# A change to a kernel

A Trainium2 kernel in raw Bass. Each change is traced through the code before it is run; then its result is given, and at the end why.

## The inputs

From the reference program:

~~~python
kernel_name = 'mk_sandwich_d1_jaxref_r8_1efdc5'
~~~

The reference program's inputs, by name, type and shape:

~~~text
L0_attn_in_sequence_bwc: float32 [2, 2048, 128]
L0_attn_projection_1nck: float32 [1, 16, 128, 8]
L0_attn_halves: float32 [16, 28]
L0_attn_diagonals_nk: float32 [16, 8]
L0_attn_mixer_w: float32 [128, 128]
L0_attn_mixer_b: float32 [128]
L0_ffn_gate_w: float32 [8, 128]
L0_ffn_beta: float32 [8]
L0_ffn_gate_proj_w: float32 [8, 128, 256]
L0_ffn_up_proj_w: float32 [8, 128, 256]
L0_ffn_down_proj_w: float32 [8, 256, 128]
L0_ffn_shared_gate_w: float32 [1, 128, 256]
L0_ffn_shared_up_w: float32 [1, 128, 256]
L0_ffn_shared_down_w: float32 [1, 256, 128]
~~~

## The kernel

This version passes the check below. Parts that the changes do not touch are left out, as marked.

~~~python
from contextlib import ExitStack
import concourse.bass as bass
from concourse import mybir
F32 = mybir.dt.float32
F32R = mybir.dt.float32r
BF16 = mybir.dt.bfloat16
I32 = mybir.dt.int32
U32 = mybir.dt.uint32
ALU = mybir.AluOpType
ACT = mybir.ActivationFunctionType
AX = mybir.AxisListType
P = 128
G = 4
EPS = 1e-5
TOPK = 2
def build_sandwich(nc, x, proj, halves, diag, mixer_w, mixer_b, gate_w, beta,
                   wg, wu, wd, sg, su, sd, out):
    B, W, C = x.shape
    H, K = diag.shape
    E, _, M = wg.shape
    MC = M // P
    TPB = W // P
    QS = TPB // G
    STEPS = B * QS
    TILES = B * TPB
    T = B * W
    assert C == P and H * K == P and B == 2 and TOPK * M == 4 * P and STEPS == E
    REGION = T + P
    XN, W0, W1, DEST, ID, PS = 0, P, P + 1, P + 2, P + 3, P + 4
    SENT_ROW = P + 4
    ROW = 2 * P + 4
    ALL_ROWS = E * REGION
    UNROLL = 12
    FIRST = (T + (E - 1) * (P - 1)) // P
    SECOND = FIRST
    SLOTS = FIRST + SECOND
    EARLY = 5
    LATE = FIRST - UNROLL
    assert (EARLY * G * P - E * (P - 1)) // P >= UNROLL
    NOWHERE = ALL_ROWS + P
    SENT = 16 * G
    RING = 24
    GROUPS = -(-SLOTS // UNROLL)
    x_v = x.rearrange("b (p j) c -> p b j c", p=P)
    out_v = out.rearrange("b (p j) c -> p b j c", p=P)
    with ExitStack() as ctx:
        def sb(name, shape, dt=F32):
            return ctx.enter_context(nc.sbuf_tensor(name, shape, dt))
        def sem(name):
            return ctx.enter_context(nc.semaphore(name))
        low_d = nc.dram_tensor("lower_rows", [ALL_ROWS + P, SENT_ROW], F32).ap()
        high_d = nc.dram_tensor("higher_rows", [ALL_ROWS + P, ROW], F32).ap()
        res_d = nc.dram_tensor("token_results", [T, C], F32).ap()
        res_v = res_d.rearrange("(p t) c -> p t c", p=P)
        X = sb("X", [P, B, TPB, C])
        xnT = sb("xnT", [P, B, TPB * P])
        x1 = sb("x1", [P, B, TPB, C])
        DIRECT = STEPS - 2
# ... lines 59 to 86 left out
        WT = sb("WT", [P, P])
# ... lines 88 to 96 left out
        LT = sb("LT", [P, P])
# ... lines 98 to 110 left out
        shift1 = sb("shift1", [P, STEPS, G])
        sumsq = [sb(f"sumsq{u}", [P, G]) for u in range(2)]
        vpe = [sb(f"vpe_{u}", [P, 2, G]) for u in range(2)]
        rstd = [sb(f"rstd_{u}", [P, 2, G]) for u in range(2)]
        st3 = [sb(f"st3_{u}", [P, G, 6]) for u in range(2)]
        mv3 = [sb(f"mv3_{u}", [P, G, 2]) for u in range(2)]
        src = [sb(f"src{u}", [P, G, SENT_ROW]) for u in range(STEPS)]
        slot = [sb(f"slot{u}", [P, G], U32) for u in range(STEPS)]
# ... lines 119 to 162 left out
        COPIES = 6
        AHEAD = 4
        BEHIND = 3
# ... lines 166 to 173 left out
        bank = [ctx.enter_context(nc.psum_tensor(f"bank{i}", [P, 512], F32)) for i in range(8)]
# ... lines 175 to 190 left out
        slot_ps = [bank[n] for n in (1, 3, 4, 5, 6, 7, 0, 2)]
        z_ps = bank + bank[0:1]
        x_in = [sem(f"x_in{n}") for n in range(STEPS)]
        attn_w_in = sem("attn_w_in")
# ... lines 195 to 232 left out
        xT_sb = sem("xT_sb")
        logits_mm = sem("logits_mm")
        lgb_done = sem("lgb_done")
        choose_c = sem("choose_c")
        mask_done = sem("mask_done")
        th_done = sem("th_done")
        prob_c = sem("prob_c")
        prefix_mm = sem("prefix_mm")
        place_c = sem("place_c")
        src_done = sem("src_done")
        rows_out = [sem(f"rows_out_{n}") for n in ("early", "late")]
        gu_mm = sem("gu_mm")
        silu_done = sem("silu_done")
        hid_done = sem("hid_done")
        ysh_mm = sem("ysh_mm")
        ysh_done = sem("ysh_done")
        down_c = sem("down_c")
        empty_out = sem("empty_out")
        pads_out = sem("pads_out")
        high_pads = sem("high_pads")
        tab_c = sem("tab_c")
        pad_ready = sem("pad_ready")
        row_table = sem("row_table")
        expert_table = sem("expert_table")
        early_c = sem("early_c")
        ids_done = sem("ids_done")
        early_tables = sem("early_tables")
        tab2_c = sem("tab2_c")
        second_tables = sem("second_tables")
        row_in = [sem(f"row_in{v}") for v in range(RING)]
        rowT_tr = sem("rowT_tr")
        xTr_done = sem("xTr_done")
        act_cur = sem("act_cur")
        dve_cur = sem("dve_cur")
        slot_mm = sem("slot_mm")
        slot_silu = sem("slot_silu")
        slot_hid = sem("slot_hid")
        y_mm = sem("y_mm")
        first_done = sem("first_done")
        first_landed = sem("first_landed")
        sum2_done = sem("sum2_done")
        store_out = [sem(f"store_out{v}") for v in range(RING)]
        y_in = [sem(f"y_in{n}") for n in range(STEPS)]
        units = [(n, 0, G) for n in range(STEPS - 1)] + [(STEPS - 1, 0, G // 2), (STEPS - 1, G // 2, G // 2)]
        UNITS = len(units)
        ROOT = 5
        root_done = sem("root_done")
        newton_c = sem("newton_c")
        z_mm = sem("z_mm")
        sumsq4_done = sem("sumsq4_done")
        ln4_c = sem("ln4_c")
        sum_done = sem("sum_done")
        out_sent = sem("out_sent")
        block = ctx.enter_context(nc.Block())
        def after(eng, s, value):
            if not isinstance(value, int) or value > 0:
                eng.wait_ge(s, value)
        def ring(r):
            return r % RING
        def uses(v):
            return len(range(v, SLOTS, RING))
        def group(j):
            return slice(j * UNROLL, min((j + 1) * UNROLL, SLOTS))
        def length(j):
            return min(UNROLL, SLOTS - j * UNROLL)
        def wait_tables(eng, j):
            if j == 0:
                eng.wait_ge(early_tables, 1)
            else:
                eng.wait_ge(expert_table, 1)
            if (j + 1) * UNROLL > FIRST:
                eng.wait_ge(second_tables, 1)
        def tiles(t, s):
            return t[:, s // QS, s % QS * G:(s % QS + 1) * G]
        def tile(t, s, i):
            return t[:, s // QS, s % QS * G + i, :]
        def bc(ap, axis, shape):
            return ap.unsqueeze(axis).to_broadcast(shape)
        @block.sync
        def _(sp):
            for s in range(QS):
                sp.dma_start(tiles(X, s), tiles(x_v, s)).then_inc(x_in[s], 16)
            sp.dma_start(Wc[:], proj[0].rearrange("n c k -> c n k")).then_inc(attn_w_in, 16)
            sp.dma_start(mix[:], mixer_w).then_inc(attn_w_in, 16)
            sp.dma_start(mixb[:], mixer_b.rearrange("(c a) -> c a", a=1), allow_slow_non_contiguous=True).then_inc(attn_w_in, 16)
            for s in range(QS, STEPS):
                sp.dma_start(tiles(X, s), tiles(x_v, s)).then_inc(x_in[s], 16)
            sp.dma_start(gw[:], gate_w).then_inc(router_w_in, 16)
            sp.dma_start(beta_bc[:], bc(beta, 0, [P, E])).then_inc(router_w_in, 16)
            sp.dma_start(gu_f[:, E, 0:M], sg[0]).then_inc(shared_in, 16)
            sp.dma_start(gu_f[:, E, M:2 * M], su[0]).then_inc(shared_in, 16)
            sp.dma_start(down[:, E, :, :], sd[0].rearrange("(a p) h -> p a h", p=P)).then_inc(shared_in, 16)
            sp.dma_start(gu_f[:, 0:E, 0:M], wg.rearrange("e h m -> h e m")).then_inc(gu_in, 16)
            sp.dma_start(gu_f[:, 0:E, M:2 * M], wu.rearrange("e h m -> h e m")).then_inc(gu_in, 16)
            for e in range(E):
                sp.dma_start(down[:, e, :, :], wd[e].rearrange("(a p) h -> p a h", p=P)).then_inc(down_in, 16)
            sp.wait_ge(route_consts, 1)
            sp.dma_start(low_d[ALL_ROWS:ALL_ROWS + P, :], empty_row[:, 0:SENT_ROW]).then_inc(empty_out, 16)
            sp.dma_start(high_d[ALL_ROWS:ALL_ROWS + P, :], empty_row[:]).then_inc(empty_out, 16)
            first_row = [sp.alloc_register(f"first_row{v}") for v in range(UNROLL)]
            def load(r):
                after(sp, store_out[ring(r)], r // RING * 16)
                row = sp.snap(first_row[r % UNROLL], min_val=0, max_val=ALL_ROWS)
                if r < FIRST:
                    sp.dma_start(rowt[ring(r)][:, 0:SENT_ROW], low_d[bass.ds(row, P), :]).then_inc(row_in[ring(r)], 16)
                else:
                    sp.dma_start(rowt[ring(r)][:, :], high_d[bass.ds(row, P), :]).then_inc(row_in[ring(r)], 16)
            sp.wait_ge(early_tables, 1)
# ... lines 341 to 371 left out
            for s in range(0, STEPS, 2):
                sp.dma_start(tiles(first_y, s), res_v[:, s * G:(s + 1) * G, :]).then_inc(y_in[s], 16)
            for n, (s, at, count) in enumerate(units):
                sp.wait_ge(sum_done, n + 1)
                sp.dma_start(tiles(out_v, s)[:, at:at + count], tiles(first_y, s)[:, at:at + count]).then_inc(out_sent, 16)
            sp.wait_ge(out_sent, 16 * UNITS)
        @block.gpsimd
        def _(gp):
            done = [0]
            def link(ins):
                done[0] += 1
                ins.then_inc(pool_chain, 1)
                gp.wait_ge(pool_chain, done[0])
            nc.gpsimd.memset(mhalf[:], -0.5)
            nc.gpsimd.memset(ucomp[:], 0.0).then_inc(zeroed, 1)
# ... lines 387 to 389 left out
            nc.gpsimd.memset(ones_row[:], 1.0)
            nc.gpsimd.tensor_scalar(lower[:], ident[0:2, 0:1], 1.0, None, ALU.subtract)
            nc.gpsimd.tensor_scalar(centre[:], ident[:], 1.0 / P, None, ALU.subtract).then_inc(consts, 1)
            link(nc.gpsimd.memset(headmask[:], 1.0))
            link(nc.gpsimd.affine_select(out=headmask[:], in_=headmask[:], compare_op=ALU.is_ge, fill=0.0,
# ... lines 395 to 413 left out
            def ln1(s):
                gp.wait_ge(mv1_done, s + 1)
                nc.gpsimd.tensor_scalar(nmean1[:, s, :], mv1[:, s, :, 0], -1.0, None, ALU.mult)
                gp.wait_ge(vpe1_done, s + 1)
                link(nc.gpsimd.tensor_tensor(rstd1[:, s, :], vpe1[:, s, :], mhalf[:, 0, :], ALU.pow))
                nc.gpsimd.tensor_tensor(shift1[:, s, :], nmean1[:, s, :], rstd1[:, s, :],
                                        ALU.mult).then_inc(ln1_done, 1)
            for s in range(QS):
                ln1(s)
            gp.wait_ge(metric_in, 16 * K)
            nc.gpsimd.tensor_tensor(ubig[:].rearrange("p (h k) -> p h k", h=H),
                                    bc(ucomp[:], 1, [P, H, K]), headmask[:], ALU.mult).then_inc(metric_ready, 1)
            link(nc.gpsimd.tensor_scalar(iddiag[:], ident[:], dcomp[:], None, ALU.mult))
            gp.wait_ge(metric_ready, 1)
            nc.gpsimd.tensor_tensor(udiag[:], ubig[:], iddiag[:], ALU.add).then_inc(metric_ready, 1)
            ln1(QS)
# ... lines 430 to 434 left out
            link(nc.gpsimd.affine_select(out=upto[:], in_=upto[:], compare_op=ALU.is_ge, fill=0.0,
                                         base=0, pattern=[[1, E], [-1, E]], channel_multiplier=0))
            nc.gpsimd.memset(eps_col[:], EPS)
            link(nc.gpsimd.memset(empty_row[:], 0.0))
            nc.gpsimd.memset(empty_row[:, DEST:ID + 1].bitcast(I32), NOWHERE).then_inc(route_consts, 1)
            ln1(QS + 1)
            def powers(i, lo=0, hi=2):
                u = i % 2
                if lo == 0:
                    gp.wait_ge(vpe3_done, i + 1)
                    after(gp, xt_done, (i - 1) * G)
                if hi == 2:
                    gp.wait_ge(vpe2_done, i + 2)
                    after(gp, x1_done, i * G)
                ins = nc.gpsimd.tensor_tensor(rstd[u][:, lo:hi, :], vpe[u][:, lo:hi, :], mhalf[:, lo:hi, :], ALU.pow)
                if lo == 0:
                    ins.then_inc(rstd3_done, 1)
                else:
                    ins.then_inc(rstd2_done, 1)
            def scatter(i):
                gp.wait_ge(src_done, i + 1)
                for n in range(G):
                    nc.gpsimd.indirect_dma_start(
                        low_d, bass.IndirectOffsetOnAxis(ap=slot[i][:, n:n + 1], axis=0),
                        src[i][:, n, :], None).then_inc(rows_out[i >= EARLY], 16)
            powers(-1, lo=1)
            ln1(QS + 2)
            powers(0, hi=1)
            powers(0, lo=1)
            ln1(QS + 3)
            for i in range(STEPS):
                if i + 1 < STEPS:
                    powers(i + 1, hi=2 if i + 2 < STEPS else 1)
                scatter(i)
            def landed(r):
                gp.wait_ge(store_out[ring(r)], 16 * (r // RING + 1))
                gp.sem_inc(first_landed, 1)
            for r in range(FIRST):
                gp.wait_ge(first_done, r + 1)
                nc.gpsimd.indirect_dma_start(
                    high_d, bass.IndirectOffsetOnAxis(ap=rowt[ring(r)][:, DEST:DEST + 1].bitcast(U32), axis=0),
                    rowt[ring(r)][:, :], None, bounds_check=ALL_ROWS - 1, oob_is_err=False
                ).then_inc(store_out[ring(r)], 16)
                if r >= 3:
                    landed(r - 3)
            for r in range(FIRST - 3, FIRST):
                landed(r)
            for r in range(FIRST, SLOTS):
                gp.wait_ge(sum2_done, r - FIRST + 1)
                nc.gpsimd.indirect_dma_start(
                    res_d, bass.IndirectOffsetOnAxis(ap=rowt[ring(r)][:, ID:ID + 1].bitcast(U32), axis=0),
                    rowt[ring(r)][:, PS:PS + P], None, bounds_check=T - 1, oob_is_err=False
                ).then_inc(store_out[ring(r)], 16)
            for n, (s, at, count) in enumerate(units[:ROOT]):
                u = n % 2
                after(gp, sum_done, n - 1)
                gp.wait_ge(sumsq4_done, n + 1)
                nc.gpsimd.tensor_scalar(vpe[u][:, 1, 0:count], sumsq[u][:, 0:count], 1.0 / P, EPS, ALU.mult,
                                        ALU.add).then_inc(ln4_c, 1)
                gp.wait_ge(ln4_c, 2 * n + 1)
                nc.gpsimd.tensor_tensor(rstd[u][:, 1, 0:count], vpe[u][:, 1, 0:count], mhalf[:, 0, 0:count],
                                        ALU.pow).then_inc(ln4_c, 1)
        @block.scalar
        def _(act):
            act.wait_ge(zeroed, 1)
            nc.scalar.activation(table_in[:], mhalf[:, 0, :], ACT.Silu)
            act.dma_start(dcomp[:], diag.rearrange("h (k a) -> (h k) a", a=1),
                          allow_slow_non_contiguous=True).then_inc(metric_in, 16)
            off = 0
            for k in range(K - 1):
                act.dma_start(ucomp[k:P:K, k + 1:K], halves[:, off:off + K - 1 - k],
                              allow_slow_non_contiguous=True).then_inc(metric_in, 16)
                off += K - 1 - k
            def normalise(s, first, last):
                if first == 0:
                    act.wait_ge(ln1_done, s + 1)
                    after(act, gram_tr, s - 3)
                for i in range(first, last):
                    nc.scalar.activation(xn[s % 4][:, i, :], tile(X, s, i), ACT.Identity, bias=shift1[:, s, i:i + 1],
                                         scale=rstd1[:, s, i:i + 1]).then_inc(xn_done, 1)
            def weight_copy(n, dst, of):
                act.wait_ge(prep_mm, n)
                nc.scalar.activation(dst[:], of, ACT.Copy).then_inc(prep_sb, 1)
            def gram_copy(b):
                act.wait_ge(gram_done, b + 1)
                nc.scalar.activation(S_sb[b][:], S_ps[b], ACT.Copy).then_inc(chain_sb[b], 1)
            def chain_copy(b, n, dst):
                act.wait_ge(chain_mm[b], n)
                nc.scalar.activation(dst[b][:], chain_ps[b], ACT.Copy).then_inc(chain_sb[b], 1)
            def LT_copy():
                act.wait_ge(LT_mm, 1)
                nc.scalar.activation(LT[:], LT_ps, ACT.Copy).then_inc(LT_sb, 1)
            def squares(i):
                act.wait_ge(attn_mm, i + 1)
                after(act, vpe2_done, i - 1)
                for n in range(G):
                    last = nc.scalar.activation(junk[i % 2][:, n, :], attn_ps[i][:, n * P:(n + 1) * P], ACT.Square,
                                                accum_out=sumsq[i % 2][:, n:n + 1])
                last.then_inc(sumsq_done, 1)
            def xT_copy(i):
                act.wait_ge(xT_tr, i + 1)
                after(act, gu_mm, (i - 1) * MC)
                nc.scalar.activation(xT[i % 2][:], xT_ps[:, :], ACT.Copy).then_inc(xT_sb, 1)
            def tanh(i):
                act.wait_ge(lgb_done, i + 1)
                after(act, prob_c, (i - 1) * 2)
                nc.scalar.activation(th[i % 2][:], lg_ps, ACT.Tanh, scale=0.5).then_inc(th_done, 1)
            def silu(i, a):
                act.wait_ge(gu_mm, i * MC + a + 1)
                after(act, hid_done, (i - 1) * MC + a + 1)
                nc.scalar.activation(silT[a][:], gate_ps[a][:, :], ACT.Silu).then_inc(silu_done, 1)
            def ysh_copy(i):
                act.wait_ge(ysh_mm, i + 1)
                nc.scalar.activation(yshT[:, i, :], ysh_ps[:, :], ACT.Copy).then_inc(ysh_done, 1)
            def centre_down(e, n):
                for a in range(MC):
                    last = nc.scalar.activation(down_junk[:, a, :], down[:, e, a, :], ACT.Copy, scale=-1.0 / C,
                                                accum_out=down_nmean[:, e, a:a + 1])
                last.then_inc(down_c, 1)
                act.wait_ge(down_c, 2 * n + 1)
                for a in range(MC):
                    last = nc.scalar.activation(down[:, e, a, :], down[:, e, a, :], ACT.Identity,
                                                bias=down_nmean[:, e, a:a + 1])
                last.then_inc(down_c, 1)
# ... lines 559 to 598 left out
                centre_down(i, i + 1)
            for i in range(STEPS - 2, STEPS):
                for a in range(MC):
                    silu(i, a)
            def row_copy(r):
                act.wait_ge(rowT_tr, r + 1)
                after(act, slot_mm, r - 5)
                nc.scalar.activation(xTr[r % 6][:], slot_ps[r % 8][:, 0:P], ACT.Copy).then_inc(xTr_done, 1)
            gate_of = [act.alloc_register(f"gate_of{v}") for v in range(UNROLL)]
            def gate_experts(j):
                wait_tables(act, j)
                act.reg_load(gate_of[0:length(j)], exp_i[0:1, group(j)])
            def weight_copy_of(r):
                at = 0
                e = act.snap(gate_of[r % UNROLL], min_val=0, max_val=E - 1)
                nc.scalar.activation(wcur[r % COPIES][:, at:at + M],
                                     gu_f[:, bass.ds(e, 1), at:at + M].rearrange("p a m -> p (a m)"),
                                     ACT.Copy).then_inc(act_cur, 1)
            def routed(r):
                if r < SLOTS:
                    act.wait_ge(slot_mm, r + 1)
                    after(act, slot_hid, r - 3)
                    nc.scalar.activation(sgate[r % 4], slot_ps[r % 8][:, 0:M], ACT.Silu).then_inc(slot_silu, 1)
                if r + BEHIND < SLOTS:
                    row_copy(r + BEHIND)
                if r + AHEAD < SLOTS:
                    if (r + AHEAD) % UNROLL == 0:
                        gate_experts((r + AHEAD) // UNROLL)
                    weight_copy_of(r + AHEAD)
            act.wait_ge(gu_in, 32)
            gate_experts(0)
            for r in range(AHEAD):
                weight_copy_of(r)
            for r in range(BEHIND):
                row_copy(r)
            ysh_copy(DIRECT - 1)
            for r in range(SLOTS):
                routed(r)
            for v in range(RING):
                act.wait_ge(store_out[v], 16 * uses(v))
            for s in range(1, STEPS, 2):
                act.dma_start(tiles(first_y, s), res_v[:, s * G:(s + 1) * G, :]).then_inc(y_in[s], 16)
            act.wait_ge(route_consts, 1)
            nc.scalar.activation(table_in[:, 0:1], eps_col[:], ACT.Sqrt, scale=1.0)
            for n, (s, at, count) in enumerate(units):
                u = n % 2
                act.wait_ge(z_mm, n + 1)
                after(act, ln4_c, min(n - 1, ROOT) * 2)
                if n >= ROOT + 2:
                    act.wait_ge(newton_c, (n - 1 - ROOT) * 4)
                for i in range(count):
                    last = nc.scalar.activation(junk[u][:, i, :], z_ps[n][:, i * P:(i + 1) * P], ACT.Square,
                                                accum_out=sumsq[u][:, i:i + 1])
                last.then_inc(sumsq4_done, 1)
                if n >= ROOT:
                    act.wait_ge(sumsq4_done, n + 1)
                    nc.scalar.activation(root[u][:, 0:count], sumsq[u][:, 0:count], ACT.Sqrt, bias=eps_col[:],
                                         scale=1.0 / P).then_inc(root_done, 1)
        @block.vector
        def _(dve):
            def stats1(s):
                dve.wait_ge(x_in[s], 16)
                for i in range(G):
                    nc.vector.bn_stats(st1[s % 2][:, i, :], tile(X, s, i)).then_inc(st1_w, 1)
                for i in range(G):
                    dve.wait_ge(st1_w, s * G + i + 1)
                    last = nc.vector.bn_aggr(mv1[:, s, i, :], st1[s % 2][:, i, :])
                last.then_inc(mv1_done, 1)
                dve.wait_ge(mv1_done, s + 1)
                nc.vector.tensor_scalar(vpe1[:, s, :], mv1[:, s, :, 1], EPS, None, ALU.add).then_inc(vpe1_done, 1)
            def xnT_copy(s):
                dve.wait_ge(gram_tr, s + 1)
                nc.vector.tensor_copy(xnT[:, s // QS, s % QS * G * P:(s % QS + 1) * G * P],
                                      xnT_ps[s % 2][:, :]).then_inc(xnT_done, 1)
            def head_blocks(b):
                dve.wait_ge(chain_mm[b], 2)
                nc.vector.tensor_tensor(Gm[b][:], chain_ps[b], headmask[:].rearrange("p h k -> p (h k)"),
                                        ALU.mult).then_inc(chain_sb[b], 1)
            nc.vector.memset(warm[:], 0.0).then_inc(warm_set, 1)
            for n in range(QS):
                stats1(n)
            xnT_copy(0)
            stats1(4)
            xnT_copy(1)
            xnT_copy(2)
            dve.wait_ge(metric_ready, 2)
            dve.wait_ge(ubigT_mm, 1)
            nc.vector.tensor_tensor(metric[:], ubigT_ps, udiag[:], ALU.add).then_inc(metric_ready, 1)
            xnT_copy(3)
            dve.wait_ge(prep_mm, 3)
            nc.vector.tensor_copy(bias_hi[:], bias_ps).then_inc(bias_ready, 1)
            dve.wait_ge(bias_ready, 1)
            nc.vector.scalar_tensor_tensor(out=bias_2[:], in0=bias_hi[:].bitcast(F32), scalar=lower[:], in1=bias_ps,
                                           op0=ALU.mult, op1=ALU.add).then_inc(bias_ready, 1)
            head_blocks(0)
            stats1(5)
            stats1(6)
            stats1(7)
            def second_power(i):
                if i < 2:
                    dve.wait_ge(rstd2_done, i + 1)
                else:
                    dve.wait_ge(rstd3_done, i)
            def variance2(i):
                dve.wait_ge(sumsq_done, i + 1)
                if i >= 2:
                    second_power(i - 2)
                nc.vector.tensor_scalar(vpe[(i - 1) % 2][:, 1, :], sumsq[i % 2][:], 1.0 / P, EPS, ALU.mult,
                                        ALU.add).then_inc(vpe2_done, 1)
            def residual(i):
# ... lines 709 to 714 left out
                for n in range(G):
                    dve.wait_ge(x1_done, i * G + n + 1)
                    nc.vector.bn_stats(st3[i % 2][:, n, :], tile(x1, i, n)).then_inc(st3_w, 1)
                for n in range(G):
                    dve.wait_ge(st3_w, i * G + n + 1)
                    last = nc.vector.bn_aggr(mv3[i % 2][:, n, :], st3[i % 2][:, n, :])
                last.then_inc(mv3_done, 1)
                dve.wait_ge(mv3_done, i + 1)
                after(dve, rstd3_done, i - 1)
                nc.vector.tensor_scalar(vpe[i % 2][:, 0, :], mv3[i % 2][:, :, 1], EPS, None, ALU.add).then_inc(vpe3_done, 1)
            def normalise(i):
                dve.wait_ge(rstd3_done, i + 1)
                for n in range(G):
                    nc.vector.tensor_scalar(src[i][:, n, XN:XN + P], tile(x1, i, n), mv3[i % 2][:, n, 0:1],
                                            rstd[i % 2][:, 0, n:n + 1], ALU.subtract, ALU.mult).then_inc(xt_done, 1)
            def choose(i):
                CH = 4
                def link(ins, n):
                    ins.then_inc(choose_c, 1)
                    dve.wait_ge(choose_c, i * CH + n)
# ... lines 735 to 737 left out
                for n in range(G):
                    last = nc.vector.max(mx[:, n, :], lgb[:, n, :])
                link(last, 1)
                for n in range(G):
                    last = nc.vector.max_index(ix[:, n, :], mx[:, n, :], lgb[:, n, :])
                link(last, 2)
                nc.vector.tensor_tensor(pair[:, :, 0], ix[:, :, 0], ix[:, :, 1], ALU.min)
                link(nc.vector.tensor_tensor(pair[:, :, 1], ix[:, :, 0], ix[:, :, 1], ALU.max), 3)
                link(nc.vector.tensor_tensor(chosen[:], iota8[:].unsqueeze(1).unsqueeze(1).to_broadcast([P, G, TOPK, E]),
                                             bc(pair[:], 3, [P, G, TOPK, E]), ALU.is_equal), 4)
                after(dve, prefix_mm, i)
                nc.vector.tensor_copy(mask[:, 0:G, :], chosen[:].rearrange("p i k e -> p i (k e)")).then_inc(mask_done, 1)
                dve.wait_ge(th_done, i + 1)
# ... lines 751 to 770 left out
            def hidden(i, a):
                dve.wait_ge(silu_done, i * MC + a + 1)
                nc.vector.tensor_tensor(hT[i][a], silT[a][:], up_ps[a][:, :], ALU.mult).then_inc(hid_done, 1)
            def early_counts():
                nc.vector.tensor_tensor(cnti[0][:], carry[0:1, 0:E], regbase[0:1, 0:E], ALU.subtract).then_inc(early_c, 1)
            def early_ends():
                n = [1]
                def link(ins):
                    n[0] += 1
                    ins.then_inc(early_c, 1)
                    dve.wait_ge(early_c, n[0])
# ... lines 782 to 788 left out
            def early_rows():
                n = [5]
                def link(ins):
                    n[0] += 1
                    ins.then_inc(early_c, 1)
                    dve.wait_ge(early_c, n[0])
                dve.wait_ge(early_c, 5)
                nc.vector.tensor_scalar(upto_e[:, 1:E + 1], ends[0][:], float(UNROLL * P), None, ALU.min)
                link(nc.vector.tensor_tensor(early_past[:], bc(iota_r[:, 0:UNROLL], 2, [1, UNROLL, E]),
                                             bc(ends[0][:], 1, [1, UNROLL, E]), ALU.is_ge))
# ... lines 799 to 806 left out
            def last_counts():
                nc.vector.tensor_copy(pad_row[:], carry[0:1, :]).then_inc(pad_ready, 1)
                nc.vector.scalar_tensor_tensor(out=cnti[2][:], in0=carry[0:1, E:2 * E], scalar=float(P - 1),
                                               in1=regbase[0:1, E:2 * E], op0=ALU.add, op1=ALU.subtract).then_inc(tab2_c, 1)
                nc.vector.scalar_tensor_tensor(out=cnti[1][:], in0=carry[0:1, 0:E], scalar=float(P - 1),
                                               in1=regbase[0:1, 0:E], op0=ALU.add, op1=ALU.subtract).then_inc(tab_c, 1)
            def table_part(n):
# ... lines 814 to 839 left out
                elif n == 9:
                    nc.vector.tensor_scalar(row_i[:, UNROLL:FIRST], row_g[:], float(E * REGION), None,
                                            ALU.min).then_inc(row_table, 1)
                elif n == 10:
                    nc.vector.tensor_reduce(exp_f[:], past, axis=AX.X, op=ALU.add).then_inc(tab_c, 1)
                elif n == 11:
                    dve.wait_ge(tab_c, 11)
                    nc.vector.tensor_scalar(exp_i[:, UNROLL:FIRST], exp_f[:], float(E - 1), None,
                                            ALU.min).then_inc(expert_table, 1)
            def second_part(n):
                dve.wait_ge(tab2_c, n + 1)
                if n == 0:
                    ins = nc.vector.tensor_scalar(nrows_i[2][:], cnti[2][:], 7, 7, ALU.logical_shift_right,
                                                  ALU.logical_shift_left)
                elif n == 1:
                    ins = nc.vector.tensor_copy(nrows[2][:], nrows_i[2][:])
                elif n == 2:
                    ins = nc.vector.tensor_tensor(ends8[2][:], upto[:], bc(nrows[2][:], 1, [1, E, E]), ALU.mult)
                elif n == 3:
                    nc.vector.tensor_scalar(step_of[3][:], nrows[2][:], -1.0, float(REGION), ALU.mult, ALU.add)
                    ins = nc.vector.tensor_reduce(ends[2][:], ends8[2][:], axis=AX.X, op=ALU.add)
                elif n == 4:
                    ins = nc.vector.tensor_tensor(past2[:], bc(iota_r[:], 2, [1, SECOND, E]),
                                                  bc(ends[2][:], 1, [1, SECOND, E]), ALU.is_ge)
                elif n == 5:
                    ins = nc.vector.tensor_tensor(past2_s[:], past2[:], bc(step_of[3][:], 1, [1, SECOND, E]), ALU.mult)
                elif n == 6:
                    dve.wait_ge(tab_c, 4)
                    ins = nc.vector.tensor_tensor(past2_n[:], past2[:], bc(left[:], 1, [1, SECOND, E]), ALU.mult)
                elif n == 7:
                    ins = nc.vector.tensor_reduce(row2_f[:], past2_s[:], axis=AX.X, op=ALU.add)
                elif n == 8:
                    ins = nc.vector.tensor_reduce(need_f[:], past2_n[:], axis=AX.X, op=ALU.add)
                elif n == 9:
                    ins = nc.vector.tensor_reduce(exp2_f[:], past2[:], axis=AX.X, op=ALU.add)
                elif n == 10:
                    nc.vector.tensor_scalar(need_i[:], need_f[:], 1.0 / P, float(UNROLL), ALU.mult, ALU.add)
                    ins = nc.vector.tensor_tensor(row2_g[:], row2_f[:], iota_r[:], ALU.add)
                elif n == 11:
                    nc.vector.tensor_scalar(exp_i[:, FIRST:SLOTS], exp2_f[:], float(E - 1), None, ALU.min)
                    nc.vector.tensor_scalar(row_i[:, FIRST:SLOTS], row2_g[:], float(ALL_ROWS), None,
                                            ALU.min).then_inc(second_tables, 1)
                    return
                ins.then_inc(tab2_c, 1)
            variance2(0)
# ... lines 885 to 895 left out
            for i in range(1, STEPS):
# ... lines 897 to 906 left out
                if i == 1:
                    xnT_copy(7)
                else:
                    hidden(i - 2, 1)
                places(i)
# ... lines 912 to 920 left out
            for i in range(STEPS - 2, STEPS):
                for a in range(MC):
                    hidden(i, a)
                    for n in ((0, 1), (2, 3), (4,), range(5, 12))[(i - STEPS + 2) * MC + a]:
                        table_part(n)
            up_of = [dve.alloc_register(f"up_of{v}") for v in range(UNROLL)]
            def up_experts(j):
                wait_tables(dve, j)
                dve.reg_load(up_of[0:length(j)], exp_i[0:1, group(j)])
            def up_copy(r):
                e = dve.snap(up_of[r % UNROLL], min_val=0, max_val=E - 1)
                nc.vector.tensor_copy(wcur[r % COPIES][:, M:2 * M],
                                      gu_f[:, bass.ds(e, 1), M:2 * M].rearrange("p a m -> p (a m)")).then_inc(dve_cur, 1)
            dve.wait_ge(gu_in, 32)
            up_experts(0)
            for r in range(AHEAD):
                up_copy(r)
            def first_sum(r):
                row = rowt[ring(r)]
                nc.vector.tensor_scalar(row[:, PS:PS + P], slot_ps[r % 8][:, 0:C], row[:, W0:W0 + 1], None,
                                        ALU.mult).then_inc(first_done, 1)
            def second_sum(r):
                row = rowt[ring(r)]
                nc.vector.scalar_tensor_tensor(out=row[:, PS:PS + P], in0=slot_ps[r % 8][:, 0:C], scalar=row[:, W1:W1 + 1],
                                               in1=row[:, PS:PS + P], op0=ALU.mult, op1=ALU.add).then_inc(sum2_done, 1)
            def routed(r):
                if r < SLOTS:
                    dve.wait_ge(slot_silu, r + 1)
                    after(dve, y_mm, r - 5)
                    nc.vector.tensor_tensor(hid[r % 6], sgate[r % 4], slot_ps[r % 8][:, M:2 * M],
                                            ALU.mult).then_inc(slot_hid, 1)
                if r + AHEAD < SLOTS:
                    if (r + AHEAD) % UNROLL == 0:
                        up_experts((r + AHEAD) // UNROLL)
                    up_copy(r + AHEAD)
                if BEHIND <= r < SLOTS + BEHIND:
                    n = r - BEHIND
                    dve.wait_ge(y_mm, n + 1)
                    if n < FIRST:
                        first_sum(n)
                    else:
                        second_sum(n)
                if r < 12:
                    second_part(r)
            for r in range(SLOTS + BEHIND):
                routed(r)
            for n in range(UNITS + 3):
                if n >= 3:
                    m = n - 3
                    s, at, count = units[m]
                    u = m % 2
                    if m < ROOT:
                        dve.wait_ge(ln4_c, m * 2 + 2)
                    else:
                        at_c = (m - ROOT) * 4
                        dve.wait_ge(sumsq4_done, m + 1)
                        nc.vector.tensor_scalar(vpe[u][:, 1, 0:count], sumsq[u][:, 0:count], -0.5 / P, -0.5 * EPS, ALU.mult,
                                                ALU.add)
                        dve.wait_ge(root_done, m - ROOT + 1)
                        nc.vector.reciprocal(guess[u][:, 0:count], root[u][:, 0:count]).then_inc(newton_c, 1)
                        dve.wait_ge(newton_c, at_c + 1)
                        nc.vector.tensor_tensor(guess2[u][:, 0:count], guess[u][:, 0:count], guess[u][:, 0:count],
                                                ALU.mult).then_inc(newton_c, 1)
                        dve.wait_ge(newton_c, at_c + 2)
                        nc.vector.tensor_tensor(guess2[u][:, 0:count], guess2[u][:, 0:count], vpe[u][:, 1, 0:count],
                                                ALU.mult).then_inc(newton_c, 1)
                        dve.wait_ge(newton_c, at_c + 3)
                        nc.vector.scalar_tensor_tensor(
                            out=rstd[u][:, 1, 0:count], in0=guess2[u][:, 0:count], scalar=1.5, in1=guess[u][:, 0:count],
                            op0=ALU.add, op1=ALU.mult).then_inc(newton_c, 1)
                        dve.wait_ge(newton_c, at_c + 4)
                    for i in range(count):
                        last = nc.vector.scalar_tensor_tensor(
                            out=tile(first_y, s, at + i), in0=z_ps[m][:, i * P:(i + 1) * P],
                            scalar=rstd[u][:, 1, i:i + 1], in1=tile(x1, s, at + i), op0=ALU.mult, op1=ALU.add)
                    last.then_inc(sum_done, 1)
        @block.tensor
        def _(pe):
            mm = nc.tensor.matmul
            Wf = Wc[:].rearrange("p h k -> p (h k)")
            def warm_up(n):
                for _ in range(n):
                    mm(warm_ps[:, :], warm[:, 0:P], warm[:], start=True, stop=True)
            def weights():
                pe.wait_ge(attn_w_in, 48)
                nc.tensor.transpose(WT_ps, Wf, ident[:]).then_inc(prep_mm, 1)
                mm(mixT_ps, mix[:], centre[:], start=True, stop=True).then_inc(prep_mm, 1)
                mm(bias_ps, mixb[:].to_broadcast([P, 2]), centre[:], start=True, stop=True).then_inc(prep_mm, 1)
            def router_weights():
                pe.wait_ge(router_w_in, 32)
                nc.tensor.transpose(gwT_ps, gw[:], ident[0:E, 0:E]).then_inc(prep_mm, 1)
            def gram(s):
                b = s // QS
                for i in range(G):
                    pe.wait_ge(xn_done, s * G + i + 1)
                    last = mm(S_ps[b], xn[s % 4][:, i, :], xn[s % 4][:, i, :], start=s % QS == 0 and i == 0,
                              stop=i == G - 1, skip_group_check=True)
                    if s % QS == QS - 1 and i == G - 1:
                        last.then_inc(gram_done, 1)
                    if i == 0:
                        after(pe, xnT_done, s - 1)
                    last = nc.tensor.transpose(xnT_ps[s % 2][:, i * P:(i + 1) * P], xn[s % 4][:, i, :], ident[:])
                last.then_inc(gram_tr, 1)
            def link(b, n, left, right):
                pe.wait_ge(chain_sb[b], n)
                mm(chain_ps[b], left, right, start=True, stop=True).then_inc(chain_mm[b], 1)
            def metric_T():
                pe.wait_ge(metric_ready, 1)
                nc.tensor.transpose(ubigT_ps, ubig[:], ident[:]).then_inc(ubigT_mm, 1)
            def metric_W():
                pe.wait_ge(metric_ready, 3)
                pe.wait_ge(prep_sb, 1)
                mm(LT_ps, metric[:], WT[:], start=True, stop=True).then_inc(LT_mm, 1)
            def attention(i):
                b = i // QS
                if i == 0:
                    pe.wait_ge(bias_ready, 2)
                if i % QS == 0:
                    pe.wait_ge(chain_sb[b], 5)
                pe.wait_ge(xnT_done, i + 1)
                if i >= 2:
                    pe.wait_ge(x1_done, (i - 1) * G)
                mm(attn_ps[i][:, :], ones_r[:], bc(bias_2[:], 1, [2, G, C]), start=True, stop=False,
# ... lines 1044 to 1070 left out
            def rows_T(i):
                for n in range(G):
                    pe.wait_ge(xt_done, i * G + n + 1)
                    if n == 0:
                        after(pe, xT_sb, i)
                        after(pe, ysh_done, i - 3)
                    last = nc.tensor.transpose(xT_ps[:, n * P:(n + 1) * P], src[i][:, n, XN:XN + P], ident[:])
                last.then_inc(xT_tr, 1)
            def logits(i):
                pe.wait_ge(xT_sb, i + 1)
                after(pe, place_c, i * 3)
                for n in range(G):
                    last = mm(lg_ps[:, n, :], xT[i % 2][:, n * P:(n + 1) * P], gwT[:], start=True, stop=True)
                last.then_inc(logits_mm, 1)
            def prefix(i):
                pe.wait_ge(mask_done, i + 1)
                pe.wait_ge(th_done, i + 1)
                mm(pre_ps, below[:], mask[:], start=True, stop=False)
                for n in range(G):
                    last = mm(pre_ps[:, n + 1:G + 1, :], ones_b[:], bc(mask[:, n, :], 1, [P, G - n, TOPK * E]),
                              start=False, stop=n == G - 1)
                last.then_inc(prefix_mm, 1)
            def shared(i, a, part):
# ... lines 1094 to 1099 left out
                if part == 0:
                    after(pe, silu_done, (i - 1) * MC + a + 1)
                else:
                    after(pe, hid_done, (i - 1) * MC + a + 1)
                at = part * M + a * P
                ps = (gate_ps, up_ps)[part][a]
# ... lines 1106 to 1108 left out
            def shared_down(i):
                if i == 0:
                    pe.wait_ge(down_c, 2)
                pe.wait_ge(hid_done, (i + 1) * MC)
                pe.wait_ge(xT_sb, min(i + 4, STEPS))
                after(pe, ysh_done, i)
                for a in range(MC):
                    last = mm(ysh_ps[:, :], down[:, E, a, :], hT[i][a], start=a == 0, stop=a == MC - 1)
                last.then_inc(ysh_mm, 1)
# ... lines 1118 to 1146 left out
            def row_T(r):
                pe.wait_ge(row_in[ring(r)], r // RING * 16 + 16)
                if r == 2:
                    pe.wait_ge(hid_done, STEPS * MC)
                if r == 7:
                    pe.wait_ge(ysh_done, DIRECT)
                if r >= 8:
                    after(pe, first_done, min(r - 7, FIRST))
                    after(pe, sum2_done, r - 7 - FIRST)
                nc.tensor.transpose(slot_ps[r % 8][:, 0:P], rowt[ring(r)][:, XN:XN + P], ident[:]).then_inc(rowT_tr, 1)
            experts = [[pe.alloc_register(f"expert{k}_{v}") for v in range(UNROLL)] for k in range(2)]
            def expert(r):
                return bass.ds(pe.snap(experts[r // UNROLL % 2][r % UNROLL], min_val=0, max_val=E - 1), 1)
            def load_experts(j):
                wait_tables(pe, j)
                pe.reg_load(experts[j % 2][0:length(j)], exp_i[0:1, group(j)])
            def routed(r):
                v = r % UNROLL
                if r < SLOTS:
                    pe.wait_ge(xTr_done, r + 1)
                    pe.wait_ge(act_cur, r + 1)
                    pe.wait_ge(dve_cur, r + 1)
                    for n in range(2 * MC):
                        last = mm(slot_ps[r % 8][:, n * P:(n + 1) * P], wcur[r % COPIES][:, n * P:(n + 1) * P],
                                  xTr[r % 6][:], start=True, stop=True)
                    last.then_inc(slot_mm, 1)
                if v == 10 and r // UNROLL + 1 < GROUPS:
                    load_experts(r // UNROLL + 1)
                if r + BEHIND < SLOTS:
                    row_T(r + BEHIND)
                if r >= BEHIND:
                    n = r - BEHIND
                    e = expert(n)
                    pe.wait_ge(slot_hid, n + 1)
                    for a in range(MC):
                        last = mm(slot_ps[n % 8][:, 0:C], hid[n % 6][:, a * P:(a + 1) * P], down[:, e, a, :], start=a == 0,
                                  stop=a == MC - 1)
                    last.then_inc(y_mm, 1)
# ... lines 1185 to 1197 left out
            def add(n, of, start, stop):
                s, at, count = units[n]
                return mm(z_ps[n][:, 0:count * P], ident[:],
                          tiles(of, s)[:, at:at + count].rearrange("p i c -> p (i c)"), start=start, stop=stop,
                          skip_group_check=True)
            def add_shared(n):
                s, at, count = units[n]
                for i in range(at, at + count):
                    part = z_ps[n][:, (i - at) * P:(i - at + 1) * P]
                    if s < DIRECT:
                        mm(part, yshT[:, s, i * P:(i + 1) * P], ident[:], start=i == at, stop=False,
                           skip_group_check=True)
                        continue
                    for a in range(MC):
                        mm(part, hT[s][a][:, i * P:(i + 1) * P], down[:, E, a, :], start=i == at and a == 0,
                           stop=False, skip_group_check=True)
            for n in range(STEPS):
                add_shared(n)
            for n, (s, at, count) in enumerate(units):
                if n == STEPS:
                    pe.wait_ge(sum_done, 1)
                    add_shared(n)
                pe.wait_ge(y_in[s], 16)
                add(n, first_y, False, True).then_inc(z_mm, 1)
_INS = ["L0_attn_in_sequence_bwc", "L0_attn_projection_1nck", "L0_attn_halves", "L0_attn_diagonals_nk",
        "L0_attn_mixer_w", "L0_attn_mixer_b", "L0_ffn_gate_w", "L0_ffn_beta", "L0_ffn_gate_proj_w",
        "L0_ffn_up_proj_w", "L0_ffn_down_proj_w", "L0_ffn_shared_gate_w", "L0_ffn_shared_up_w",
        "L0_ffn_shared_down_w"]
def kernel(**inputs):
# ... lines 1227 to 1231 left out
    for name in _INS:
        a = np.ascontiguousarray(inputs[name])
        arrays[f"in_{name}"] = a
        args.append(nc.dram_tensor(f"in_{name}", a.shape, mybir.dt.from_np(a.dtype), kind="ExternalInput").ap())
    shape = inputs[_INS[0]].shape
    args.append(nc.dram_tensor("out_0", shape, F32, kind="ExternalOutput").ap())
    build_sandwich(nc, *args)
    r = run_bass_kernel_spmd(nc, [arrays], core_ids=[0])
    return r.results[0]["out_0"]
~~~

## The check

Each version is built for the chip and then run in the instruction-level simulator with its race detector on. The run must end, and the outputs must be finite and agree with the reference within bounds. A version can fail by a data race, a semaphore race, a deadlock, NaN or inf, wrong values, a read of memory that it has not written, or a refusal by the build. The simulator fills memory that was never written with NaN and refuses most reads of bytes that still belong to an earlier tile.

## Change 1, to the kernel above

~~~diff
--- before.py
+++ after.py
@@ -276,11 +276,20 @@
         units = [(n, 0, G) for n in range(STEPS - 1)] + [(STEPS - 1, 0, G // 2), (STEPS - 1, G // 2, G // 2)]
         UNITS = len(units)
         ROOT = 5
+        MOMENTS = (1, 3)
+        assert max(MOMENTS) < ROOT
+        def squared(n):
+            return n - sum(m < n for m in MOMENTS)
+        def powered(n):
+            return 2 * n - sum(m < n for m in MOMENTS)
         root_done = sem("root_done")
         newton_c = sem("newton_c")
         z_mm = sem("z_mm")
         sumsq4_done = sem("sumsq4_done")
         ln4_c = sem("ln4_c")
+        st4_w = sem("st4_w")
+        mv4_done = sem("mv4_done")
+        vpe4_done = sem("vpe4_done")
         sum_done = sem("sum_done")
         out_sent = sem("out_sent")
         block = ctx.enter_context(nc.Block())
@@ -488,10 +497,13 @@
             for n, (s, at, count) in enumerate(units[:ROOT]):
                 u = n % 2
                 after(gp, sum_done, n - 1)
-                gp.wait_ge(sumsq4_done, n + 1)
-                nc.gpsimd.tensor_scalar(vpe[u][:, 1, 0:count], sumsq[u][:, 0:count], 1.0 / P, EPS, ALU.mult,
-                                        ALU.add).then_inc(ln4_c, 1)
-                gp.wait_ge(ln4_c, 2 * n + 1)
+                if n in MOMENTS:
+                    gp.wait_ge(vpe4_done, MOMENTS.index(n) + 1)
+                else:
+                    gp.wait_ge(sumsq4_done, squared(n + 1))
+                    nc.gpsimd.tensor_scalar(vpe[u][:, 1, 0:count], sumsq[u][:, 0:count], 1.0 / P, EPS, ALU.mult,
+                                            ALU.add).then_inc(ln4_c, 1)
+                    gp.wait_ge(ln4_c, powered(n) + 1)
                 nc.gpsimd.tensor_tensor(rstd[u][:, 1, 0:count], vpe[u][:, 1, 0:count], mhalf[:, 0, 0:count],
                                         ALU.pow).then_inc(ln4_c, 1)
         @block.scalar
@@ -642,8 +654,10 @@
             nc.scalar.activation(table_in[:, 0:1], eps_col[:], ACT.Sqrt, scale=1.0)
             for n, (s, at, count) in enumerate(units):
                 u = n % 2
+                if n in MOMENTS:
+                    continue
                 act.wait_ge(z_mm, n + 1)
-                after(act, ln4_c, min(n - 1, ROOT) * 2)
+                after(act, ln4_c, powered(max(min(n - 1, ROOT), 0)))
                 if n >= ROOT + 2:
                     act.wait_ge(newton_c, (n - 1 - ROOT) * 4)
                 for i in range(count):
@@ -651,7 +665,7 @@
                                                 accum_out=sumsq[u][:, i:i + 1])
                 last.then_inc(sumsq4_done, 1)
                 if n >= ROOT:
-                    act.wait_ge(sumsq4_done, n + 1)
+                    act.wait_ge(sumsq4_done, squared(n + 1))
                     nc.scalar.activation(root[u][:, 0:count], sumsq[u][:, 0:count], ACT.Sqrt, bias=eps_col[:],
                                          scale=1.0 / P).then_inc(root_done, 1)
         @block.vector
@@ -964,16 +978,26 @@
                     second_part(r)
             for r in range(SLOTS + BEHIND):
                 routed(r)
+            def moments(n, k):
+                dve.wait_ge(z_mm, n + 1)
+                for i in range(G):
+                    nc.vector.bn_stats(st3[0][:, i, :], z_ps[n][:, i * P:(i + 1) * P]).then_inc(st4_w, 1)
+                for i in range(G):
+                    dve.wait_ge(st4_w, k * G + i + 1)
+                    last = nc.vector.bn_aggr(mv3[0][:, i, :], st3[0][:, i, :])
+                last.then_inc(mv4_done, 1)
+                dve.wait_ge(mv4_done, k + 1)
+                nc.vector.tensor_scalar(vpe[n % 2][:, 1, :], mv3[0][:, :, 1], EPS, None, ALU.add).then_inc(vpe4_done, 1)
             for n in range(UNITS + 3):
                 if n >= 3:
                     m = n - 3
                     s, at, count = units[m]
                     u = m % 2
                     if m < ROOT:
-                        dve.wait_ge(ln4_c, m * 2 + 2)
+                        dve.wait_ge(ln4_c, powered(m + 1))
                     else:
                         at_c = (m - ROOT) * 4
-                        dve.wait_ge(sumsq4_done, m + 1)
+                        dve.wait_ge(sumsq4_done, squared(m + 1))
                         nc.vector.tensor_scalar(vpe[u][:, 1, 0:count], sumsq[u][:, 0:count], -0.5 / P, -0.5 * EPS, ALU.mult,
                                                 ALU.add)
                         dve.wait_ge(root_done, m - ROOT + 1)
@@ -994,6 +1018,8 @@
                             out=tile(first_y, s, at + i), in0=z_ps[m][:, i * P:(i + 1) * P],
                             scalar=rstd[u][:, 1, i:i + 1], in1=tile(x1, s, at + i), op0=ALU.mult, op1=ALU.add)
                     last.then_inc(sum_done, 1)
+                if n - 1 in MOMENTS:
+                    moments(n - 1, MOMENTS.index(n - 1))
         @block.tensor
         def _(pe):
             mm = nc.tensor.matmul
~~~

### Trace

1. The diff, hunk by hunk.
 - Setup: `MOMENTS = (1, 3)`, helpers `squared` and `powered`, new semaphores `st4_w`, `mv4_done`, `vpe4_done`.
 - Gpsimd: units 1 and 3 drop the `tensor_scalar` on `sumsq[u]` and wait on `vpe4_done`; the other units' counts on `sumsq4_done` and `ln4_c` are renumbered.
 - Scalar: units 1 and 3 are skipped; the `ln4_c` and own `sumsq4_done` waits are renumbered.
 - Vector: new `moments(n, k)` reads `z_ps[n]` (banks 1 and 3), writes `st3[0]`, `mv3[0]` and `vpe[1][:, 1, :]`; waits in the final loop are renumbered; calls come at loop trips n=2 and n=4.

2. Sizes. `stats1(7)` is the last statistics call and `stats1` indexes `mv1[:, s]` over STEPS, so STEPS = 8 and QS = 4. Units 0..6 have count 4, and units 7 and 8 have count 2. UNITS is 9 and ROOT is 5. Both moment units have count G, so the full-width slices in `moments` match gpsimd's `0:count`.

3. Does `powered` match the real `ln4_c` increments? Units 0..4 now add 2, 1, 2, 1, 2, giving totals 2, 3, 5, 6, 8. `powered(1..5)` is 2, 4-1=3, 6-1=5, 8-2=6, 10-2=8. Gpsimd's middle wait `powered(n) + 1` is 1 for n=0, 4 for n=2 and 7 for n=4. Each is exactly the count after that unit's own `tensor_scalar`. All increments come from one engine, whose `tensor_scalar` and pow are separated by that wait, so the counts agree.

4. Does `squared` match `sumsq4_done`? Scalar increments for units 0, 2, 4, 5, 6, 7, 8, giving 1 to 7. `squared(n+1)` is 1 for n=0, 3-1=2 for n=2, 5-2=3 for n=4, then 4, 5, 6, 7 for n=5..8. Gpsimd, scalar and vector all use this formula. A stale `n + 1` would have asked for 9 at the last unit; none is left in the printed lines.

5. Scalar buffer reuse. Its wait is `powered(max(min(n - 1, ROOT), 0))`.
 - n=0: 0, no wait.
 - n=2: `powered(1)` = 2. `sumsq[0]` was read by unit 0's gpsimd `tensor_scalar`, which is done at count 1.
 - n=4: 5, past unit 2's read at count 4.
 - n=5: 6. Buffer `sumsq[1]` has no unit 1 or 3 user any more; its previous reader is `variance2(7)` on vector. Count 6 needs `vpe4_done`, which vector raises far later in its stream, behind cross-engine waits, so that read is ordered.
 - n=6: 8, past unit 4's read at 7.
 - n=7 and 8: the `newton_c` waits 4 and 8 are untouched and cover the vector reads of units 5 and 6.
The same waits order the two `junk` buffers, since `ln4_c` at 2 already implies `sumsq4_done` at 1.

6. Is `vpe[1][:, 1, :]` written by vector while gpsimd still reads it? Before `moments(1, 0)` the last reader of part 1 is `powers(5)`, which raises `rstd3_done` to 6; `normalise(7)` waits for 8. `powers(7)` has `hi=1` and reads only part 0. Before `moments(3, 1)` the reader is unit 1's pow, which raises `ln4_c` to 3. At trip n=4 vector first handles m=1 with `dve.wait_ge(ln4_c, powered(m + 1))` = 3, and only then reaches `moments(3, 1)`. Before unit 5's write at m=5, m=4 waited for 8, past unit 3's pow. Three writes, each behind its reader.

7. Does gpsimd see the value written? `gp.wait_ge(vpe4_done, MOMENTS.index(n) + 1)` is 1 for unit 1 and 2 for unit 3, raised by the `tensor_scalar` that writes `vpe[n % 2]` with n odd; gpsimd reads `vpe[u]` with u = 1. The second increment cannot precede the first wait, because it lies behind `ln4_c` at 3. The write to `rstd[1]` is guarded by `after(gp, sum_done, n - 1)`: 0 for unit 1, where `vpe4_done` stands behind all earlier vector readers, and 2 for unit 3, past unit 1's sum.

8. Could `st3[0]` and `mv3[0]` still be in use? Their printed accesses are all on vector: `residual(6)` and `normalise(6)` are the last for index 0. `residual` waits on `mv3_done`, so the `st3` reads are finished. The last `mv3[0]` reads raise `xt_done`, which feeds `rows_T`, `xT_sb`, the logits and the tanh that vector waits on before routing ends. `moments(3, 1)` overwrites `st3[0]` after `mv4_done` 1, and `mv3[0]` after the `ln4_c` 3 that depends on the `tensor_scalar` reading it. Parts of `residual` and the allocation lines are left out; the printed declarations make both plain buffers.

9. Read after write inside `moments`. `bn_aggr` i waits for `st4_w` at k*4+i+1: 1..4, then 5..8, and each `bn_stats` adds one. The VectorE page of the Trainium skill warns that the drain does not make a same-engine read after write safe. Here a semaphore stands at both links, `st4_w` and then `mv4_done` at k+1. `mv4_done` hangs on the last of four aggregates; the queue is strict FIFO, so the earlier three precede it.

10. PSUM. Is bank 1 or 3 touched by another engine during the new reads? `dve.wait_ge(z_mm, n + 1)` waits for 2 or 4, after `add(n, ..., True)`, the last tensor write of that bank. Later adds go to banks 2, 4..7, and unit 8 reuses bank 0 only. Scalar's squares skip units 1 and 3, so scalar no longer reads these banks. The PSUM page of the Trainium skill allows VectorE reads of any dtype there, one PSUM input per instruction; `bn_stats` has one, `z_ps[n][:, i * P:(i + 1) * P]`, 128 fp32. Legal.

11. Deadlock. Trip n=2: vector needs `z_mm` 2, hence `y_in[0]` and `y_in[1]`, which the sync and scalar queues issue without waiting on any unit. Tensor waits on `sum_done` 1 only at unit 8. Trip n=3 needs `ln4_c` 2 from gpsimd unit 0, fed by scalar unit 0. Trip n=4 needs 3, fed by trip n=2, and then `z_mm` 4. Gpsimd unit 2 needs `sum_done` 1 from trip 3; unit 3 needs `sum_done` 2 and `vpe4_done` 2, both from trip 4. Trip 5 wants 5, trip 6 wants 6, and trip 7 wants 8 while unit 4 needs `sum_done` 3 from trip 5. Every wait points backwards.

12. Values. The old figure was mean square plus EPS; the new one is variance plus EPS from `mv3[0][:, :, 1]`, the field `stats1` and `residual` use. Do they differ? Only by the squared mean, and `centre_down` subtracts each row mean of `down`, so z has mean near zero. The output multiplies `z_ps[m]` by `rstd` without subtracting a mean, which already rests on that. Difference at rounding level.

13. Build. Three more semaphores join those declared, against the 256 on the core in the Trainium skill's overview, of which some are reserved; the exact total cannot be formed with declarations left out. No SBUF or PSUM is added, and all operands start at partition 0.

14. Weighing. No fault was found in the counts, reuse or waiting order. The riskiest new access is `moments(3, 1)` rewriting `vpe[1][:, 1, :]` and `mv3[0]`; it is closed by `dve.wait_ge(ln4_c, powered(m + 1))` at m=1, placed before it in the same trip. The forecast is that the version passes, with residual doubt on the left-out allocation lines.

Verdict before the run: it passes the check (chance of passing: 91 in 100).

### Result

The version passed the check. It also gave the right result on a Trainium2 chip.

## Why change 1 passed

A near version failed with a data race:

~~~text
RaceCondition: Single-core race (core 0)
WRITE(vpe_1) without proper synchronization with prior op READ(vpe_1) which is Pool instruction #188, but this WRITE is only synchronized with Pool instructions through #187.
Prior Instruction I-1840 :  PL TensorTensor wait:S[vpe4_done]>=1 out=[dt.float32@rstd_1_set+4:[[8, 128], [1, 4]]] in=[dt.float32@vpe_1_set+4:[[8, 128], [1, 4]], dt.float32@mhalf_set:[[8, 128], [1, 4]]] op=AluOpType.pow  update:S[ln4_c]++1
[cut]
~~~

From that version to this one:

~~~diff
--- before.py
+++ after.py
@@ -990,6 +990,4 @@
                 nc.vector.tensor_scalar(vpe[n % 2][:, 1, :], mv3[0][:, :, 1], EPS, None, ALU.add).then_inc(vpe4_done, 1)
             for n in range(UNITS + 3):
-                if n - 1 in MOMENTS:
-                    moments(n - 1, MOMENTS.index(n - 1))
                 if n >= 3:
                     m = n - 3
@@ -1021,4 +1019,6 @@
                             scalar=rstd[u][:, 1, i:i + 1], in1=tile(x1, s, at + i), op0=ALU.mult, op1=ALU.add)
                     last.then_inc(sum_done, 1)
+                if n - 1 in MOMENTS:
+                    moments(n - 1, MOMENTS.index(n - 1))
         @block.tensor
         def _(pe):
~~~

The weak place is the second use of `vpe[1][:, 1, :]`. Units 1 and 3 share u = 1, so `moments(3, 1)` rewrites the bytes that Pool's `pow` for unit 1 reads.

In this version trip n=4 first handles m=1. There `dve.wait_ge(ln4_c, powered(m + 1))` waits for 3. `ln4_c` gets two increments from unit 0 and one from unit 1's `pow`, so 3 means that the read is complete. Only after that wait does the call at the foot of the trip reach the `tensor_scalar` that writes `vpe[n % 2]`.

The near version called `moments` at the head of the trip. There vector had waited only for m=0, `powered(1)` = 2, which covers unit 0 alone. The message names exactly this: a write of `vpe_1` against the read in I-1840, the `pow` that waits on `vpe4_done` at 1 and increments `ln4_c`. The write was ordered only through Pool instruction #187, one short of #188.

The rule comes from the message, and the code supplies the count: a write must be synchronized with the reading engine through the earlier read's instruction, here by a wait that the reader's own increment satisfies. The new helpers agree with it: `powered(1..5)` gives 2, 3, 5, 6, 8, the real totals after each unit. The version also gave the right result on the chip.

The trace in hindsight. The forecast was right. Step 6 decided it: it set the wait for 3 at m=1 before `moments(3, 1)` in the same trip, which is the order that the near version broke. Recounting the units, `squared`, `powered` and the `newton_c` waits of 4 and 8 agrees with the code. Step 13 left the total of semaphores open, since declarations are left out; the build settles that they fit. Step 8 leaned on left-out allocation and `residual` lines, and step 12 partly on left-out calls of `centre_down`; the pass settles these doubts for this check.

To carry over. When a computation that writes a two-deep buffer moves to another engine, find the wait that covers the previous user's read on the old engine, and check that the new call stands after that wait, also where both stand in the same loop trip.
